# A change to a kernel

A Trainium2 kernel in raw Bass. Each change is traced through the code before it is run; then its result is given, and at the end why.

## The inputs

The reference program's inputs, by name, type and shape:

~~~text
x: float32 [4, 512, 512]
cond_2048: float32 [4, 512]
pos_BxS: int32 [4, 512]
mask_1x1xSxS_ff0: float32 [1, 1, 512, 512]
L0_cond_Wqkv: float32 [1536, 512]
L0_cond_q_bias: float32 [512]
L0_cond_v_bias: float32 [512]
L0_cond_scale_mul_log: float32 [1, 16, 1, 1]
L0_cond_Wproj: float32 [512, 512]
L0_cond_bproj: float32 [512]
L0_cond_Wada: float32 [3072, 512]
L0_cond_bada: float32 [3072]
L0_cond_Wfc1: float32 [2048, 512]
L0_cond_bfc1: float32 [2048]
L0_cond_Wfc2: float32 [512, 2048]
L0_cond_bfc2: float32 [512]
L1_cond_W_ada: float32 [1024, 512]
L1_cond_b_ada: float32 [1024]
L1_cond_Wq: float32 [512, 512]
L1_cond_Wkd: float32 [128, 512]
L1_cond_Wku: float32 [128, 128]
L1_cond_Wvu: float32 [128, 128]
L1_cond_Wo: float32 [512, 512]
L2_cond_ln1_w: float32 [512]
L2_cond_ln1_tw: float32 [512, 512]
L2_cond_ln2_w: float32 [512]
L2_cond_ln2_tw: float32 [512, 512]
L2_cond_Wq: float32 [512, 512]
L2_cond_Wk: float32 [64, 512]
L2_cond_Wv: float32 [64, 512]
L2_cond_Wo: float32 [512, 512]
L2_cond_Wg: float32 [2048, 512]
L2_cond_Wu: float32 [2048, 512]
L2_cond_Wd: float32 [512, 2048]
L3_cond_W1: float32 [8, 64, 256]
L3_cond_b1: float32 [8, 256]
L3_cond_W2: float32 [8, 256, 64]
L3_cond_b2: float32 [8, 64]
L3_cond_emb_W: float32 [512, 1024]
L3_cond_emb_b: float32 [1024]
L3_cond_ln_g: float32 [512]
L3_cond_ln_b: float32 [512]
L3_cond_out_W: float32 [512, 512]
L3_cond_out_b: float32 [512]
~~~

## The kernel

This version passes the check below. Parts that the changes do not touch are left out, as marked.

~~~python
from contextlib import ExitStack
import numpy as np
import concourse.bass as bass
from concourse import mybir
F32 = mybir.dt.float32
F32R = mybir.dt.float32r
I32 = mybir.dt.int32
ALU = mybir.AluOpType
ACT = mybir.ActivationFunctionType
AX = mybir.AxisListType
P = 128
B, T, C = 4, 512, 512
NT = T // P
# ... lines 14 to 18 left out
KB = 1024
# ... lines 20 to 26 left out
class Scope:
    def __init__(self, nc, ctx, tag):
        self.nc, self.ctx, self.tag, self.sems = nc, ctx, tag, []
    def sb(self, name, shape, dt=F32):
        return self.ctx.enter_context(self.nc.sbuf_tensor(f"{self.tag}_{name}", shape, dt))
    def room(self, R, name, shape, offset, dt=F32):
        return self.at(name, shape, dt, R.W0 + offset)
# ... lines 34 to 40 left out
    def runs(self):
        nums = sorted(s.num for s in self.sems)
        firsts = [n for n in nums if n - 1 not in nums]
        return [(n, next(m for m in range(n, nums[-1] + 2) if m not in nums)) for n in firsts]
# ... lines 45 to 70 left out
def modulation_products(pe, rows, g, w, ps):
    src = rows[:, 0 if g in MOD_COND else 1]
# ... lines 73 to 75 left out
def modulation_sums(pe, pick, rows, ps):
    for m in range(NK):
        mm = pe.matmul(ps[:, m * B:(m + 1) * B], rows[:, m * P:(m + 1) * P], pick[:], start=True, stop=True)
    return mm
def variances(v, x, mv, eps, rms):
    if rms:
        v.tensor_tensor(x, mv[:, :, 0], mv[:, :, 0], ALU.mult)
        v.drain()
        v.scalar_tensor_tensor(x, x, eps, mv[:, :, 1], ALU.add, ALU.add)
    else:
        v.tensor_scalar_add(x, mv[:, :, 1], eps)
    v.drain()
def inverse_deviations(v, R, i, first, last, eps, rms):
    part = slice(first, last)
    tiles = (R.rs4[:, 1, part], R.rs4[:, 0, part], R.rs4[:, 2, part], R.rs4[:, 3, part].bitcast(I32))
    if i == 0:
        v.drain()
        for n in range(first, last):
            v.bn_aggr(R.mv[:, n, :], R.st6[:, n, :])
        v.drain()
    if i == 1:
        variances(v, R.rs4[:, 0, part], R.mv[:, part], eps, rms)
        rsqrt_guess(v, *tiles)
    if i in (2, 3, 4):
        rsqrt_newton(v, *tiles)
# ... lines 101 to 115 left out
def condition(nc, R, D, weights):
    with ExitStack() as ctx:
        S = Scope(nc, ctx, "cond")
        NL0, NW = 4, 3
        groups = list(range(NL0)) + [NMOD, NMOD + 1]
        RING = 4
        wh, wl = weights
        w = S.sb("w", [P, RING, NK, C])
# ... lines 124 to 126 left out
        grow = S.room(R, "grow", [B, 4, C], 24 * KB)
        rows = S.sb("rows", [P, 2, C])
        pick = S.sb("pick", [P, B])
        c32 = S.sb("c32", [P, 1, NK, COLS])
        xn = S.room(R, "xn", [P, NT, C], 56 * KB)
# ... lines 132 to 136 left out
        red, cosr = (S.room(R, n, [P, B * NT, half], a * KB) for n, a in (("red", 18), ("cosr", 20)))
        cosF = S.room(R, "cosF", [P, B * NT, 2 * half], 64 * KB)
        sinS = S.room(R, "sinS", [P, B * NT, 2 * half], 68 * KB)
# ... lines 140 to 144 left out
        w_in = [S.sem(f"w_in{i}") for i in range(RING)]
# ... lines 146 to 152 left out
        with nc.Block() as block:
            @block.sync
            def _(sp):
                def modulation(i):
                    if i >= RING:
                        sp.wait_ge(mod_mm, i - RING + 1)
                    sp.dma_start(w[:, i % RING], D["wmod"][groups[i]]).then_inc(w_in[i % RING], 16)
# ... lines 160 to 192 left out
            def _(act):
                def rows_copy(g):
# ... lines 195 to 197 left out
                    act.activation(rows[:, g % 2, :], pm[g % 2][:], ACT.Copy).then_inc(mod_rows, 1)
                def split_hi(i):
                    act.wait_ge(chunk_in[i], 16)
                    act.activation(wh[:, i * GW:(i + 1) * GW], stage[:, i, :], ACT.Copy).then_inc(chunk_hi, 1)
# ... lines 202 to 227 left out
            def _(pe):
                def products(g):
                    pe.wait_ge(w_in[g % RING], 16 * (g // RING + 1))
                    if g >= 2:
                        pe.wait_ge(mod_rows, g - 1)
                    modulation_products(pe, c32, MOD_COND[0], w[:, g % RING], pm[g % 2]).then_inc(mod_mm, 1)
                def sums(g):
# ... lines 235 to 237 left out
                    if g < NL0:
                        mm = modulation_sums(pe, pick, rows[:, g % 2], ps[g % 2])
                    else:
                        mm = pe.matmul(ps[g % 2][0:B, :], pick[:], rows[:, g % 2, :], start=True, stop=True)
# ... lines 242 to 258 left out
            def _(v):
# ... lines 260 to 269 left out
                for i in range(5):
                    inverse_deviations(v, R, i, 0, NT, L0.eps, L0.rms)
# ... lines 272 to 306 left out
class Attn:
    def __init__(self, tag, D, NG, nk, eps, rms, scale, chunks_by_tile, masked, rope, gamma):
        self.tag, self.D, self.NG, self.nk, self.eps, self.rms = tag, D, NG, nk, eps, rms
# ... lines 310 to 317 left out
        self.U = NG * NT
        self.NO = 4 * D // P
        self.base = [sum(self.nkeys[q % NT] for q in range(u)) for u in range(self.U + 1)]
NG_KEYS, HALFB = 6, 64
FAR = NG_KEYS + HALFB
WIN = FAR + P
L0 = Attn("l0a", 32, 4, 4, 1e-6, False, 1.0, (4, 4, 4, 4), True, False, True)
L1 = Attn("l1a", 32, 4, 1, 1e-5, False, float(np.float32(1.0) / np.sqrt(np.float32(32.0))), (1, 2, 3, 4), True,
          True, False)
L2 = Attn("l2a", 64, 2, 1, 1e-6, True, 1.0, (4, 4, 4, 4), False, True, False)
class Next:
    def __init__(self, eps, rms, scale_g, shift_g, weights, tiles, nm):
        self.eps, self.rms, self.scale_g, self.shift_g = eps, rms, scale_g, shift_g
        self.weights, self.tiles, self.nm = weights, tiles, nm
def mlp_weights(R, tag, nm):
    shape = [P, 2, nm, NK * BLK]
    return (R.room(R, tag + "_stage", shape, 0), R.room(R, tag + "_wh", shape, 8 * nm * KB, F32R),
            R.room(R, tag + "_wl", shape, 16 * nm * KB, F32R))
def beyond(b):
    return isinstance(b, int) and b == B
def attention(nc, R, D, L, scale_g, shift_g, nxt, fetched=()):
    U, NG, QW, KW, SW, NO = L.U, L.NG, L.QW, L.KW, L.SW, L.NO
    QKW = QW + KW
    QKV = QW + KW + L.VW
    HD = L.D
    NTILE = 4 * U
    LAG = 6
    AHEAD = 2 if L is L0 else 1
    NP = 8
# ... lines 347 to 353 stand in the diff
    NS = 2 if is2 else 3
    VS = 2
    VALL = P if is1 else HD
    NSH = 2 if is0 else 1
    with ExitStack() as ctx:
        S = Scope(nc, ctx, L.tag)
        if is0:
            WCOLS = QKV_AT + NK * C
            o_wo = QKV_AT
        elif is1:
            o_kd, o_kv, o_wo = NK * C, NK * C + NK * P, NK * C + NK * P + 256
            WCOLS = o_wo + NK * C
        else:
            o_wo = NK * 640
            WCOLS = o_wo + NK * C
        wh_at = 0 if is0 else 16 * KB if is1 else 26 * KB
        wl_at = 32 * KB if is0 else wh_at + 4 * WCOLS if is1 else 50 * KB
        if is0:
            wh, wl = fetched
        else:
# ... lines 374 to 380 stand in the diff
        if not is0:
            rawv = S.sb("rawv", [P, NT, VALL])
        SL = 2 if is0 else 4
        stack = S.sb("stack", [P, NT, SL, NSH, SW], F32R)
        if not is0:
            kst = S.sb("kst", [P, NT, L.nks, SW], F32R)
        qT = S.sb("qT", [SW, 4, T], F32R)
        kT = S.sb("kT", [SW, 4 if is0 else 2 * L.nks, P + 3 * WIN if is1 else T], F32R)
# ... lines 389 to 395 stand in the diff
        rows_by = S.sb("rows_by", [P, 2, NT])
        mod = S.sb("mod", [P, 2, NK])
        nmin = S.sb("nmin", [P, NP])
        ssum = S.sb("ssum", [P, NP])
        rinv = S.sb("rinv", [P, NP])
        if is2:
            stage, = fetched
        elif is1:
            stage = prob[:, 0:8].rearrange("p s t -> p (s t)").rearrange("p (r w) -> p r w", w=WCH)
        NM = nxt.nm
        if NM:
            pre_stage, pre_wh, pre_wl = nxt.tiles
            pre_hi = S.sem("pre_hi")
        else:
            pre_stage, = nxt.tiles
        pre_in = S.sem("pre_in")
        if L.masked:
            mask = S.sb("mask", [P, NT, L.width[-1]])
        beat = S.sb("beat", [P, NP])
        if is0:
            qb = S.sb("qb", [P, C])
            G = S.sb("G", [P, C])
            bG = S.sb("bG", [P, C])
            nrm = S.sb("nrm", [P, 4, 4 * 8])
            sq = xn[:].rearrange("p r c -> p (r c)").rearrange("p (t w) -> p t w", w=QKW)
        if L.rope:
            NTAB = NT if is1 else B * NT
            cosF = S.sb("cosF", [P, NTAB, HD])
            sinS = S.sb("sinS", [P, NTAB, HD]) if is1 else S.room(R, "sinS", [P, NTAB, HD], 68 * KB)
            rot = S.sb("rot", [P, NT, QKW]) if is1 else S.room(R, "rot", [P, NT, QKW], 44 * KB)
        if is1:
# ... lines 427 to 431 left out
            VF = S.sb("VF", [P, VS, 3, L.VW])
            wmod = S.room(R, "wmod", [P, 2, NK, C], 0)
            shift = S.sb("shift", [P, NK, B])
            wmod_in = [S.sem(f"wmod_in{i}") for i in range(2)]
            rows = S.room(R, "rows", [P, C], tail_at + 16 * KB)
# ... lines 437 to 442 left out
        psT = [S.ps(f"psT{i}", [P, 512]) for i in range(2)]
# ... lines 444 to 449 left out
        xn_done, lnT_done, hf_done, hT_done = (S.sem(n) for n in ("xn_done", "lnT_done", "hf_done", "hT_done"))
        proj_done, raw_done, st_done, kst_done = (S.sem(n) for n in ("proj_done", "raw_done", "st_done", "kst_done"))
        qT_mm, kT_mm, qT_done, kT_done = (S.sem(n) for n in ("qT_mm", "kT_mm", "qT_done", "kT_done"))
        s_done, min_done, exp_done, rinv_done, p_done = (
            S.sem(n) for n in ("s_done", "min_done", "exp_done", "rinv_done", "p_done"))
        pT_mm, pT_done, pv_done, oh_done, ol_done = (
            S.sem(n) for n in ("pT_mm", "pT_done", "pv_done", "oh_done", "ol_done"))
        out_mm, out_done, g_in, xg_done = (S.sem(n) for n in ("out_mm", "out_done", "g_in", "xg_done"))
        ck_mm, ckh_done, ckl_done, v_mm, v_done = (
            S.sem(n) for n in ("ck_mm", "ckh_done", "ckl_done", "v_mm", "v_done"))
        chunks = split_chunks(WCOLS)
        WQ = C if is1 else 640
        EARLY = -(-o_wo // WCH)
        STACK_AT = (10, 11, 13, 14) if is0 else (10, 12, 13, 14)
        PROJ_AT = {n: (hg, t) for hg, at in ((2, (0, 2, 4, 11)), (3, (23, 24, 26, 27)), (4, (42, 43, 48, 49)),
                                             (5, (50, 51, 52, 57))) for t, n in enumerate(at)}
        V_AT = {n: (hg, t) for hg, at in ((1, (5, 6, 7, 8)), (2, (32, 33, 34, 35)), (3, (37, 38, 39, 40)),
                                          (4, (53, 54, 55, 56))) for t, n in enumerate(at)}
        MOD_AT = (20, 22, 36, 38)
        OUT_AT = (((9, 10), (17, 18), (19, 20), (21, 22)) if not is2 else
                  ((12, 12), (13, 13), (14, 14), (15, 15)))
        LAST_OUT = OUT_AT[-1][1]
        NRAW = NT if is0 else NT + 3 if is1 else NT + 2
        NSMALL = 1 if is0 else 4 if is1 else 2
        PRE = 0 if is1 else NT
        FETCHED = 2 if is2 else 0
# ... lines 476 to 484 stand in the diff
            return n - (NG - 2) * GS - NORM0
# ... lines 486 to 491 stand in the diff
            return w[:, off + k * n:off + (k + 1) * n]
        def jobs(n, first, more):
            hg, s = divmod(n, GS)
            todo = []
            if hg < NG:
                if is0 and n in PROJ_AT and (more or PROJ_AT[n][0] < NG):
                    todo.append(("proj", *PROJ_AT[n]))
                if is0 and n in V_AT and (more or V_AT[n][0] < NG):
                    todo.append(("v", *V_AT[n]))
                if not is0 and more and hg == NG - 1:
                    if 0 <= s - PROJ0 < NT:
                        todo.append(("proj", NG, s - PROJ0))
                    if 0 <= s - PROJ0 - NT < 2:
                        todo.append(("kv", NG, s - PROJ0 - NT))
                    if is1 and s - PROJ0 - NT == 2:
                        todo.append(("far", NG, 0))
            if is1 and first and n in MOD_AT:
                todo.append(("mod", 0, MOD_AT.index(n)))
            if is1 and first and n - 2 in MOD_AT:
                todo.append(("sum", 0, MOD_AT.index(n - 2)))
            if norm_step(n, more) in NORM_T:
                todo.append(("norm", 0, NORM_T.index(norm_step(n, more))))
            if more and is1 and hg == NG - 2 and s == NORM0 + NT + 2:
                todo.append(("ck", 0, 0))
            for x, at in enumerate(half for tile in OUT_AT for half in tile):
                if not first and n == at or n - NTILE == at:
# ... lines 518 to 535 left out
        def with_banks(todo, last=1, held=None):
            out = []
            for job in todo:
                if second(job):
                    last, held = held, None
                else:
                    last = 1 - (last if held is None else held)
                    held = last if job[0] in ("v", "out") else held
                out.append((job, last))
            return out, last, held
        def banked(first, more, last):
            bank, held, out = 1, None, []
            for n in range(NTILE + (LAST_OUT + 2 if last else 0)):
# ... lines 549 to 551 left out
        def steps(first, more):
            before = [] if first else [((kind, hg - NG, x), i) for (kind, hg, x), i in banked(first, True, False)[-1]]
            for n, todo in enumerate(banked(first, more, not more)):
                m = n - LAG
                yield n, todo, before, None if (first and m < 0) or m > NTILE + CL else m
                before = todo
        with nc.Block() as block:
            @block.sync
            def _(sp):
# ... lines 561 to 602 left out
                else:
                    if is2:
# ... lines 605 to 607 left out
            def _(pe):
                freed = {0: [], 1: []}
                def norm_transposes(bn, t, ps):
                    pe.wait_ge(xn_done, NT * bn - PRE + (t + 1))
                    for k in range(NK):
                        mm = pe.transpose(ps[:, k * P:(k + 1) * P], xn[:, t % XS, k * P:(k + 1) * P], R.ident[:])
# ... lines 614 to 674 left out
                def run(job, i, b, bn, bo):
# ... lines 676 to 688 left out
                    elif kind == "sum":
                        pe.wait_ge(mod_rows, x + 1)
                        modulation_sums(pe, pick, rows, psA[i]).then_inc(mod_sum, 1)
# ... lines 692 to 721 left out
                def scores(b, n, first):
# ... lines 723 to 731 left out
                    if n >= since(n) or not first:
                        pe.wait_ge(min_done, b * NTILE + (n - since(n) + 1))
# ... lines 734 to 744 left out
                def pT_copied(b, m):
                    return pT_done, NTILE * b + (m + 1)
                def transposes(b, m, first):
                    if not (first and m < 2):
                        pe.wait_ge(*pT_copied(b, m - 2))
                    pe.wait_ge(p_done, b * NTILE + (m + 1))
                    qt = m // 4 % NT
                    for c in range(L.parts[qt]):
                        k0 = (FAR if qt and c == 0 else 0) if is1 else c * P
                        mm = pe.transpose(psT[m % 2][:, c * P:(c + 1) * P], prob[:, m % NP, k0:k0 + P], R.ident[:])
                    mm.then_inc(pT_mm, 1)
                def weigh(b, u, first):
                    hg, qt = divmod(u % U, NT)
                    pe.wait_ge(*pT_copied(b, 4 * u + 3))
                    if qt == 0:
                        pe.wait_ge(v_done, (b * NG + (u // NT + 1)) * (2 if is0 else 1))
                    if qt == 0 and not (first and u == 0):
                        pe.wait_ge(oh_done, b * NG * NO + u // NT * NO)
                        pe.wait_ge(ol_done, b * NG * NO + u // NT * NO)
                    nk = L.parts[qt]
                    for c in range(nk):
                        for j in range(4):
                            o, row = divmod(j * HD, P)
                            v0 = j * HD if L.nk == 4 else 0
                            if is1 and c == 1:
                                v, rows = VF[0:FAR, hg % VS, qt - 1, :], FAR
# ... lines 771 to 777 stand in the diff
                    q_k = [(qT_done, 4 * NG * b + 4), (kT_done, L.nks * (NG * b + 1))]
                    freed[0], freed[1] = q_k, q_k
                    for n, todo, _, m in steps(first, more):
                        if m is not None and m % 4 == CL and not (first and m == CL):
                            weigh(b, m // 4 - 1, first)
                        if n + AHEAD < NTILE:
                            scores(b, n + AHEAD, first)
                        elif more and n < NTILE:
                            scores(b + 1, n + AHEAD - NTILE, False)
                        if m is not None and m < NTILE:
                            transposes(b, m, first)
                        for job, i in todo:
                            run(job, i, b, b + 1, b - 1 if n < NTILE else b)
                for n, (job, i) in enumerate(with_banks(START)[0]):
                    if n == NT - PRE and not is0:
                        pe.wait_ge(w_lo, 1 if is1 else EARLY)
                    if is1 and n == 2 * NT:
                        pe.wait_ge(w_lo, EARLY)
                    run(job, i, 0, 0, 0)
                for n in range(AHEAD):
                    scores(0, n, True)
                batch(0, True, True)
                with pe.Fori(1, B - 1) as b:
                    batch(b, False, True)
                batch(B - 1, False, False)
            @block.scalar
            def _(act):
                def norm_evacuate(bn, t, ps):
                    act.wait_ge(lnT_done, NT * bn - PRE + (t + 1))
                    for k in range(NK):
                        bias = R.zero[:] if (nxt.rms if beyond(bn) else L.rms) else mod[:, 1, k:k + 1]
                        op = act.activation(xn[:, t % XS, k * P:(k + 1) * P], ps[:, k * P:(k + 1) * P], ACT.Identity,
                                            bias=bias, scale=mod[:, 0, k:k + 1])
                    op.then_inc(hf_done, 1)
                def raw_copy(b, hg, t, ps, start):
# ... lines 813 to 820 left out
                    if is0:
                        act.activation(raw[:, t, hg % 2, :], ps[:, 0:QKW], ACT.Copy).then_inc(raw_done, 1)
                    else:
                        act.activation(raw[:, t, :, 0:QW], ps[:].rearrange("p (g w) -> p g w", w=QW), ACT.Copy,
                                       scale=0.125 if is2 else 1.0).then_inc(raw_done, 1)
                def kv_copy(b, hg, i, ps, start):
# ... lines 827 to 832 left out
                    if is1:
                        for n in range(2):
                            act.activation(raw[:, 2 * i + n, :, QW:QKW],
                                           src[:, n, 0:VALL].rearrange("p (g d) -> p g d", d=HD), ACT.Copy)
                    else:
                        for n in range(NG):
                            act.activation(raw[:, tt, n, QW:QKW], src[:, :, 0:VALL], ACT.Copy)
                    act.activation(rawv[:, tt, :], src[:, :, VALL:2 * VALL], ACT.Copy).then_inc(raw_done, 1)
                def far_copy(far, ps):
                    act.activation(far[:, :, 0:NG_KEYS], ps[:, None, 0:NG_KEYS * HALFB:HALFB].to_broadcast(
                        [P, 3, NG_KEYS]), ACT.Copy)
                    act.activation(far[:, :, NG_KEYS:FAR],
                                   ps[:, HALFB:HALFB + 3 * P].rearrange("p (q c) -> p q c", c=P)[:, :, 0:HALFB],
                                   ACT.Copy)
                def k_copy(slot, ps):
                    act.activation(kT[:, slot, 0:P], ps[0:SW, 0:P], ACT.Copy)
                    for q in range(3):
                        w0 = P + q * WIN
                        act.activation(kT[:, slot, w0:w0 + NG_KEYS], ps[0:SW, 0:NG_KEYS * HALFB:HALFB], ACT.Copy)
                        op = act.activation(kT[:, slot, w0 + NG_KEYS:w0 + WIN],
                                            ps[0:SW, q * P + HALFB:q * P + HALFB + HALFB + P], ACT.Copy)
                    return op
                def v_copy(b, hg):
# ... lines 856 to 858 left out
                    if is1:
                        act.activation(VF[0:FAR, hg % VS], farv[0:FAR, :, c0:c0 + HD], ACT.Copy)
                    act.activation(V[:, hg % VS], rawv[:, :, c0:c0 + HD], ACT.Copy).then_inc(v_done, 1)
                def run(job, i, b, bn, start=False):
# ... lines 863 to 866 left out
                    elif kind == "mod":
# ... lines 868 to 870 left out
                        act.activation(rows[:], psA[i][:], ACT.Copy).then_inc(mod_rows, 1)
                    elif kind == "ck":
                        act.wait_ge(ck_mm, bn + 1)
                        far_copy(farh, psA[i])
                        act.activation(ckh[:], psA[i][:], ACT.Copy).then_inc(ckh_done, 1)
                    elif kind == "proj":
                        raw_copy(b, hg, x, psA[i], start)
                    elif kind == "v" and second(job):
                        act.wait_ge(v_mm, 2 * g + (x // 2 + 1))
                        act.activation(V[:, hg % VS, x - 1:x + 1, :],
                                       psA[i][:, 0:2 * P].rearrange("p (t c) -> p t c", t=2),
                                       ACT.Copy).then_inc(v_done, 1)
                    elif kind == "kv":
                        kv_copy(b, hg, x, psA[i], start)
                    elif kind == "far":
                        act.wait_ge(proj_done, NRAW * (b + (1 if hg == NG else 0)) + NRAW)
                        act.activation(farv[0:FAR], psA[i][0:FAR, 0:3 * P].rearrange("p (q c) -> p q c", c=P),
                                       ACT.Copy).then_inc(raw_done, 1)
                    elif kind == "k":
                        slot = x if is0 else hg % 2 * L.nks + x
                        act.wait_ge(kT_mm, L.nks * g + (x + 1))
                        if is1:
                            k_copy(slot, psA[i]).then_inc(kT_done, 1)
                        else:
                            act.activation(kT[:, slot, :], psA[i][0:SW, :], ACT.Copy).then_inc(kT_done, 1)
                    elif kind == "q":
                        act.wait_ge(qT_mm, 4 * g + (x + 1))
                        act.activation(qT[:, x, :], psA[i][0:SW, :], ACT.Copy).then_inc(qT_done, 1)
                def exps(b, n):
                    w = L.width[n // 4 % NT]
                    act.wait_ge(min_done, b * NTILE + (n + 1))
                    src = prob[:, n % NP, :]
                    act.activation(prob[:, n % NP, 0:w], src[:, 0:w], ACT.Exp, bias=nmin[:, n % NP:n % NP + 1],
                                   scale=-1.0,
                                   accum_out=ssum[:, n % NP:n % NP + 1]).then_inc(exp_done, 1)
                def pT_copy(b, m, first):
                    u, j = divmod(m, 4)
                    w = P * L.parts[u % NT]
# ... lines 909 to 917 stand in the diff
                        k = hg % NG * NO + o
                        bias = R.vb[:, k:k + 1] if is0 else R.zero[:]
                        act.activation(oTh[:, k, :], psO[o][:], ACT.Identity, bias=bias).then_inc(oh_done, 1)
                def batch(b, first, more):
                    for n, _, todo, m in steps(first, more):
                        copy = m is not None and m - CL < NTILE and not (first and m < CL)
                        if copy and (m - CL) % 4 > 0:
                            pT_copy(b, m - CL, first)
                        if n < NTILE:
                            exps(b, n)
                        if copy and (m - CL) % 4 == 0:
                            pT_copy(b, m - CL, first)
                        if is0 and first and 0 <= n - PIECE_AT < NPIECES:
                            o, w, i, at = PIECES[n - PIECE_AT]
                            act.wait_ge(w_in[i], 16)
                            if o == QKV_AT:
                                act.wait_ge(R.rows_out, 16)
                            act.activation(wh[:, o:o + w], late[i][:, at:at + w], ACT.Copy).then_inc(w_hi, 1)
                        if is0 and first and n == GS + LAG + 1:
                            act.wait_ge(w_lo, NPIECES)
                        if n % GS == LAG + 1 and n <= NTILE + LAG + 1 and not (first and n == LAG + 1):
                            o_copy(b, n // GS - 1)
                        for job, i in todo:
                            run(job, i, b, b + 1)
                        if not is0 and n % GS == VCP and (n // GS < NG - 1 or more and n // GS == NG - 1):
                            v_copy(b, n // GS + 1)
                def split_hi(some):
                    for i in some:
# ... lines 946 to 948 left out
                        act.activation(wh[:, o:o + n], stage[:, i % 2, 0:n], ACT.Copy).then_inc(w_hi, 1)
                if not is0:
                    split_hi(range(EARLY) if is2 else [0])
                for n, (job, i) in enumerate(with_banks(START)[0]):
                    if n == 2 and EARLY > 1 and is1:
                        split_hi([1])
                    if n == NT and not is0:
                        split_hi(range(min(EARLY, 2), len(chunks)))
                    run(job, i, 0, 0, True)
                if not is0:
                    v_copy(0, 0)
                batch(0, True, True)
                with act.Fori(1, B - 1) as b:
                    batch(b, False, True)
                batch(B - 1, False, False)
                if NM:
                    act.wait_ge(pre_in, 16)
                    if is2:
                        act.wait_ge(proj_done, NRAW * B)
                        act.wait_ge(st_done, 4 * NG * B)
                    for m in range(NM):
                        act.activation(pre_wh[:, 0, m, :], pre_stage[:, 0, m, :], ACT.Copy).then_inc(pre_hi, 1)
            @block.vector
            def _(v):
                def rows_of(b):
                    return 0 if beyond(b) else b * NT
                def tile_stats(n):
                    v.bn_stats(R.st6[:, n, :], R.X[:, n, :])
                def statistics(i, first, last, eps, rms):
# ... lines 978 to 985 stand in the diff
                    at = 0 if beyond(b) else b
                    v.tensor_copy(rows_by[:, 0, :], R.rs4[:, 1, bass.ds(at * NT, NT)])
                    if not rms:
                        v.tensor_copy(rows_by[:, 1, :], R.mv[:, bass.ds(at * NT, NT), 0])
                    v.tensor_copy(mod[:, 0, :], R.M[:, gain, :, bass.ds(at, 1)].rearrange("p k o -> p (k o)"))
                    if not rms:
                        v.tensor_copy(mod[:, 1, :], R.M[:, bias, :, bass.ds(at, 1)].rearrange("p k o -> p (k o)"))
                    v.drain()
                def rows_of(b):
                    return 0 if beyond(b) else b * NT
                def norm_rows(b, t):
                    if nxt.rms if beyond(b) else L.rms:
                        v.tensor_scalar_mul(xn[:, t % XS, :], R.X[:, rows_of(b) + t, :],
                                            rows_by[:, 0, t:t + 1]).then_inc(xn_done, 1)
                    else:
                        v.tensor_scalar(xn[:, t % XS, :], R.X[:, rows_of(b) + t, :], rows_by[:, 1, t:t + 1],
                                        rows_by[:, 0, t:t + 1], ALU.subtract, ALU.mult).then_inc(xn_done, 1)
                def norm_split(b, t, start=False):
                    tok = slice(t * P, (t + 1) * P)
                    hf = xn[:, t % XS, :].rearrange("p (k q) -> p k q", q=P)
                    if is0 and t == 0 and not start:
                        v.wait_ge(v_mm, 2 * NG * b)
                    v.wait_ge(hf_done, NT * b - PRE + (t + 1))
                    v.tensor_copy(hTh[:, :, tok], hf)
                    v.drain()
                    v.tensor_tensor(hTl[:, :, tok], hf, f32(hTh[:, :, tok]), ALU.subtract).then_inc(hT_done, 1)
# ... lines 1012 to 1069 left out
                def stack_head(b, hg, j, start=False):
# ... lines 1071 to 1073 left out
                    if is0:
                        src = of_group(hg).rearrange("p t (s j d) -> p t s j d", s=2, d=HD)[:, :, :, j, :]
                        part = stack[:, :, j % SL].rearrange("p t s (a d) -> p t (s a) d", d=HD)
                        v.tensor_copy(part[:, :, 0:4:3, :], src)
                        v.tensor_copy(part[:, :, 2:5:2, :], src)
                        v.drain()
                        v.tensor_tensor(part[:, :, 1:6:4, :], src, f32(part[:, :, 0:4:3, :]),
                                        ALU.subtract).then_inc(st_done, 1)
                    else:
                        src = of_group(hg)[:, :, j * HD:(j + 1) * HD]
                        part = stack[:, :, j % SL, 0, :]
                        v.tensor_copy(part[:, :, 0:HD], src)
                        if is1:
                            v.tensor_copy(part[:, :, 2 * HD:3 * HD], src)
                        v.drain()
                        v.tensor_tensor(part[:, :, HD:2 * HD], src, f32(part[:, :, 0:HD]),
                                        ALU.subtract).then_inc(st_done, 1)
                def stack_k(b, hg, start=False):
# ... lines 1092 to 1096 left out
                    for i, part in hi:
                        v.tensor_copy(kst[:, :, i, part * HD:(part + 1) * HD], src)
                    v.drain()
                    for i, part in lo:
                        op = v.tensor_tensor(kst[:, :, i, part * HD:(part + 1) * HD], src,
# ... lines 1102 to 1125 left out
                def minima(b, n, first):
                    qt = n // 4 % NT
                    w = L.width[qt]
                    v.wait_ge(s_done, b * NTILE + (n + 1))
                    if not (first and n < NP):
                        v.wait_ge(pT_mm, b * NTILE + (n - NP + 1))
# ... lines 1132 to 1136 left out
                def inverse_sums(b, u):
                    v.wait_ge(exp_done, b * NTILE + (4 * u + 4))
                    s0 = 4 * u % NP
                    v.reciprocal(rinv[:, s0:s0 + 4], ssum[:, s0:s0 + 4]).then_inc(rinv_done, 1)
                def o_rest(b, hg):
                    for o in range(NO):
                        k = hg % NG * NO + o
                        v.wait_ge(oh_done, b * NG * NO + (hg * NO + o + 1))
                        bias = R.vb[:, k:k + 1] if is0 else R.zero[:]
                        v.scalar_tensor_tensor(oTl[:, k, :], psO[o][:], bias, f32(oTh[:, k, :]), ALU.add,
                                               ALU.subtract).then_inc(ol_done, 1)
                def residual(bo, t, ps):
                    v.wait_ge(out_mm, NT * bo + (t + 1))
                    x = R.X[:, bo * NT + t, :]
                    if is0:
                        if t == 0:
                            v.wait_ge(xg_done, bo + 1)
                        v.tensor_tensor(xn[:, t % XS, :], ps[:], G[:], ALU.mult)
                        v.drain()
                        v.tensor_tensor(x, x, xn[:, t % XS, :], ALU.add).then_inc(out_done, 1)
                    else:
                        v.tensor_tensor(x, ps[:], x, ALU.add).then_inc(out_done, 1)
                def prepare(b, s, hg):
                    if is0:
                        p = s - (2 if hg == NG else 0)
                        if p == 1:
                            qk_bias(b, hg)
                        if p == 2:
# ... lines 1165 to 1178 stand in the diff
                            rope_half(b, hg, s - 1)
                        if s in (3, 4):
                            rope_cosines(b, hg, 2 * (s - 3), 2)
                        if s in (5, 6):
                            rope_add(hg, 2 * (s - 5), 2)
                        if s == 7:
                            stack_k(b, hg)
                    elif is2:
                        if s == 6:
                            rope_half(b, hg, 0)
                            rope_half(b, hg, 1)
                        if s == 7:
                            rope_cosines(b, hg)
                        if s == 9:
                            rope_add(hg)
                        if s == 10:
                            stack_k(b, hg)
                    else:
                        first_half, second_half, cos, add = (6, 7, 8, 9) if hg == NG else (1, 3, 5, 7)
                        if s == first_half:
                            rope_half(b, hg, 0)
                        if s == second_half:
                            rope_half(b, hg, 1)
                        if s == cos:
                            rope_cosines(b, hg)
                        if s == add:
                            rope_add(hg)
                        if s == 10:
                            stack_k(b, hg)
                    if s in (STACK_AT):
                        stack_head(b, hg, STACK_AT.index(s))
                def batch(b, first, more):
                    for n, _, todo, m in steps(first, more):
                        hg, s = divmod(n, GS)
                        if n < NTILE:
                            minima(b, n, first)
                        if n % 4 == 0 and n <= NTILE and not (first and n == 0):
                            inverse_sums(b, n // 4 - 1)
                        if hg < NG and (more or hg < NG - 1):
                            prepare(b, s, hg + 1)
                        if is0 and first and 0 <= n - PIECE_AT - 1 < NPIECES:
                            o, w, i, at = PIECES[n - PIECE_AT - 1]
                            v.wait_ge(w_hi, n - PIECE_AT)
                            v.tensor_tensor(wl[:, o:o + w], late[i][:, at:at + w], f32(wh[:, o:o + w]),
                                            ALU.subtract).then_inc(w_lo, 1)
                        if is0 and first and n == FIRST_AT:
                            v.wait_ge(R.x_in, 16 * (B - 1))
                        if first:
                            statistics(n - FIRST_AT, FIRST_TILE, B * NT, L.eps, L.rms)
# ... lines 1228 to 1234 stand in the diff
                        if x + 1 in NORM_T:
                            norm_rows(bn, NORM_T.index(x + 1))
                        if s == LAG + 2 and n <= NTILE + LAG + 2 and not (first and n == LAG + 2):
                            o_rest(b, hg - 1)
                        if NM and n == NTILE + LAG + 2:
                            for m in range(NM):
                                v.wait_ge(pre_hi, m + 1)
                                v.tensor_tensor(pre_wl[:, 0, m, :], pre_stage[:, 0, m, :], f32(pre_wh[:, 0, m, :]),
                                                ALU.subtract)
                        for job, i in todo:
                            run(job, i, b, b + 1, b - 1 if n <= NTILE else b)
                    v.drain()
                if is0:
                    v.wait_ge(small_in, 16 * NSMALL)
                if is1:
                    v.wait_ge(small_in, 16 * NSMALL)
                    for t in range(NT):
                        tile_stats(t)
                    for i in range(5):
                        inverse_deviations(v, R, i, 0, NT, L.eps, L.rms)
                    norm_factors(0)
                    norm_rows(0, 0)
                    norm_rows(0, 1)
                def split_lo(some):
                    for i in some:
                        o, n = chunks[i]
# ... lines 1261 to 1263 left out
                if is2:
# ... lines 1265 to 1306 left out
            def _(pool):
                if is1:
                    padded_rows(pool, R, c32, c32_zero, c32_done)
                def batch(b):
                    for u in range(U):
                        pool.wait_ge(rinv_done, b * U + (u + 1))
# ... lines 1313 to 1321 left out
                        if is0 and u >= U - 4:
                            if u == U - 4:
                                pool.wait_ge(g_in, 32 * (b + 1))
                            x = R.X[:, b * NT + (u - (U - 4)), :]
                            add = pool.tensor_tensor(x, x, bG[:], ALU.add)
                            if u == U - 1:
# ... lines 1328 to 1356 left out
def mlp(nc, R, D, tag, swiglu, eps, scale_g, shift_g, weights):
# ... lines 1358 to 1361 left out
    with ExitStack() as ctx:
        S = Scope(nc, ctx, tag)
# ... lines 1364 to 1370 left out
        xn = S.sb("xn", [P, NT, C]) if swiglu else S.room(R, "xn", [P, NT, C], 48 * KB)
        st6, mv, rs4 = R.st6, R.mv, R.rs4
        if not swiglu:
            b1c = S.sb("b1c", [P, 2 * MT])
            G = S.sb("G", [P, B, C])
            share = S.room(R, "share", [P, NT, C], 56 * KB)
            b1 = S.sb("b1", [P, HID // P])
            wmod = S.room(R, "wmod", [P, NK, C], 64 * KB)
            bG = wmod
            rows = S.sb("rows", [P, C])
# ... lines 1381 to 1398 left out
        with nc.Block() as block:
# ... lines 1400 to 1421 left out
            def _(pe):
# ... lines 1423 to 1480 left out
                def sums(n):
# ... lines 1482 to 1484 left out
                    modulation_sums(pe, pick, rows, psM[1]).then_inc(mod_sum, 1)
# ... lines 1486 to 1496 left out
            def _(act):
                def split_hi(par, m, count):
                    if not (isinstance(count, int) and count == 0):
                        act.wait_ge(w_in[par], count)
                    act.activation(wh[:, par, m, :], stage[:, par, m, :], ACT.Copy).then_inc(w_hi, 1)
# ... lines 1502 to 1513 left out
                def body(i, more, first=False):
                    if not swiglu:
                        act.drain()
                        act.activation(b1c[:], b1[:, bass.ds(i * (2 * MT), 2 * MT)], ACT.Copy)
# ... lines 1518 to 1546 left out
                def rows_copy(n):
                    act.wait_ge(mod_mm, n + 1)
                    act.activation(rows[:], psM[0][:], ACT.Copy).then_inc(mod_rows, 1)
# ... lines 1550 to 1558 left out
            def _(v):
# ... lines 1560 to 1564 left out
                def norm_scales():
# ... lines 1566 to 1569 left out
                    variances(v, rs4[:, 0, late], mv[:, late], eps, swiglu)
# ... lines 1571 to 1677 left out
def experts(nc, R, D):
# ... lines 1679 to 1685 left out
    with ExitStack() as ctx:
        S = Scope(nc, ctx, "l3")
        wh = S.room(R, "wh", [P, WCOLS], 24 * KB, F32R)
        wl = S.room(R, "wl", [P, WCOLS], 48 * KB, F32R)
        xs = S.sb("xs", [P, NT, E, 2, LAT], F32R)
        stage = S.room(R, "stage", [P, 2, WCH], 0)
        xT1 = S.room(R, "xT1", [P, E, T], 0, F32R)
# ... lines 1693 to 1719 left out
        def shared(first, last):
            seq = [] if first else [("z", k) for k in range(NK)]
            for e in range(HALF, E):
                seq += [] if first else [("o", e - HALF)]
                seq += [] if last else [("x", i) for i in X_AT.get(e, ())]
# ... lines 1725 to 1727 left out
        with nc.Block() as block:
# ... lines 1729 to 1743 left out
            def _(pe):
# ... lines 1745 to 1801 left out
                def batch(b, first, last, par):
                    banks = shared(first, last)
                    ring[:] = [(xT_done, b * E + (E - 1)), (xT_done, b * E + E)]
                    for e in range(E):
                        if e + 1 < E:
                            up(b, e + 1, par)
                        elif not last:
# ... lines 1809 to 1812 left out
                        if e >= HALF:
                            if not first:
                                out_projection(b - 1, e - HALF, banks["o", e - HALF])
                            if not last:
                                if e == min(X_AT):
                                    pe.wait_ge(xs_done, NT * (b + 2))
                                for i in X_AT.get(e, ()):
# ... lines 1820 to 1837 left out
            def _(act):
                for i, (o, n) in enumerate(chunks):
                    act.wait_ge(w_in[i % 2], 16 * (i // 2 + 1))
                    act.activation(wh[:, o:o + n], stage[:, i % 2, 0:n], ACT.Copy).then_inc(w_hi, 1)
                def x_copy(b, e, i, par):
                    act.wait_ge(xT_mm, b * E + (e + 1))
                    act.activation(xT[par][:, e, :], psX[i][:], ACT.Copy).then_inc(xT_done, 1)
# ... lines 1845 to 1859 left out
                def y_copy(b):
                    for t in range(NT):
                        act.wait_ge(yf_mm, NT * b + (t + 1))
                        act.activation(y[:, t, :], psY[t][:], ACT.Copy).then_inc(yc_done, 1)
                def batch(b, first, last, par):
                    banks = shared(first, last)
                    for e in range(E):
                        if e + 1 < E:
                            hidden(b, e + 1, first)
                        elif not last:
# ... lines 1870 to 1877 left out
                        if not last:
                            for i in X_AT.get(e, ()):
# ... lines 1880 to 1893 left out
            def _(v):
# ... lines 1895 to 1941 left out
                def batch(b, first, last):
                    banks = shared(first, last)
                    for e in range(E):
                        if e + 1 < E:
                            hidden_hi(b, e + 1, first)
                        elif not last:
# ... lines 1948 to 1957 left out
                        if 1 <= e <= NT and not last:
# ... lines 1959 to 1992 left out
def build(nc, D):
    with ExitStack() as ctx:
        R = Scope(nc, ctx, "res")
        R.X = R.sb("X", [P, B * NT, C])
        R.ident = R.sb("ident", [P, P])
        R.identr = R.sb("identr", [P, P], F32R)
        R.M = R.sb("M", [P, NMOD, NK, B])
        R.cT = R.sb("cT", [P, NK, B])
        R.sc = R.sb("sc", [P, NK, B])
        R.mb = R.sb("mb", [P, NMOD, NK])
        R.gb = R.sb("gb", [P, 2, NK])
        R.smB = R.sb("smB", [P, 16])
        R.vb = R.sb("vb", [P, NK])
        R.zero = R.sb("zero", [P, 1])
        R.hTh = R.sb("hTh", [P, NK, T], F32R)
        R.hTl = R.sb("hTl", [P, NK, T], F32R)
        R.st6 = R.sb("st6", [P, B * NT, 6])
        R.mv = R.sb("mv", [P, B * NT, 2])
        R.rs4 = R.sb("rs4", [P, 4, B * NT])
        R.sb("W", [P, ROOM // 4])
        R.W0 = nc.sbuf_base - ROOM
        R.x_in, R.tab_out, R.rows_out = (R.sem(n) for n in ("x_in", "tab_out", "rows_out"))
        cols = QKV_AT + NK * C
        w0a = (R.room(R, "l0a_wh", [P, cols], 0, F32R), R.room(R, "l0a_wl", [P, cols], 32 * KB, F32R))
        condition(nc, R, D, w0a)
        w0, w2 = mlp_weights(R, "l0m", 2), mlp_weights(R, "l2m", 3)
        stage2 = (R.room(R, "l2a_stage", [P, 2, WCH], 0),)
        attention(nc, R, D, L0, L0_SCALE1, L0_SHIFT1, Next(1e-6, False, L0_SCALE2, L0_SHIFT2, "l0m_w", w0, 2), w0a)
        mlp(nc, R, D, "l0m", False, 1e-6, L0_SCALE2, L0_SHIFT2, w0)
        attention(nc, R, D, L1, L1_SCALE, L1_SHIFT, Next(1e-6, True, L2_SCALE1, None, "l2a_w", stage2, 0))
# ... lines 2023 to 2032 left out
def layout(i):
# ... lines 2034 to 2084 left out
    for q in range(NT):
        rows, near = slice(q * P, (q + 1) * P), q * P - HALFB
        if q == 0:
            seen[rows, 0:P] = ~hidden[rows, 0:P]
        else:
            far = np.arange(NG_KEYS) * HALFB
            seen[rows, 0:NG_KEYS] = ~hidden[rows][:, far] & (far < near)
            seen[rows, NG_KEYS:WIN] = ~hidden[rows, near:near + HALFB + P]
# ... lines 2093 to 2110 left out
~~~

## The check

Each version is built for the chip and then run in the instruction-level simulator with its race detector on. The run must end, and the outputs must be finite and agree with the reference within bounds. A version can fail by a data race, a semaphore race, a deadlock, NaN or inf, wrong values, a read of memory that it has not written, or a refusal by the build. The simulator fills memory that was never written with NaN and refuses most reads of bytes that still belong to an earlier tile.

## Change 1, to the kernel above

~~~diff
--- before.py
+++ after.py
@@ -347,7 +347,7 @@
     CL = 1
     PROJ0 = 0
     NORM0 = 7 if L is L0 else LAG + 1
-    NORM_T = (0, 1, 3, 4) if L is L0 else (0, 1, 2, 3)
+    NORM_T = (0, 1, 2, 3) if L is L1 else (0, 1, 3, 4)
     VCP = max(LAG + 2, PROJ0 + NT + 3)
     GS = 4 * NT
     is0, is1, is2 = L is L0, L is L1, L is L2
@@ -374,7 +374,8 @@
             wh = S.room(R, "wh", [P, WCOLS], wh_at, F32R)
             wl = S.room(R, "wl", [P, WCOLS], wl_at, F32R)
         hTh, hTl = R.hTh, R.hTl
-        XS = 2 if is0 else NT
+        XS = NT if is1 else 2
+        RING = 4 if is0 else 8 if is1 else 6
         xn = S.sb("xn", [P, XS, C])
         NR = 2 if is0 else NG
         raw = S.room(R, "raw", [P, NT, NR, QKW], 16 * KB) if is2 else S.sb("raw", [P, NT, NR, QKW])
@@ -389,7 +390,8 @@
         V = S.sb("V", [P, VS, NT, L.VW])
         prob = S.sb("prob", [P, NP, T])
         tail_at = wl_at + 4 * WCOLS
-        PT = S.sb("PT", [P, 4, T]) if is2 else S.room(R, "PT", [P, 4, T], tail_at)
+        PT_shape = [P, RING, 2 * P if is1 else T]
+        PT = S.sb("PT", PT_shape) if is2 else S.room(R, "PT", PT_shape, tail_at)
         oTh = S.room(R, "oTh", [P, NK, T], tail_at + 8 * KB, F32R) if is1 else S.sb("oTh", [P, NK, T], F32R)
         oTl = S.sb("oTl", [P, NK, T], F32R)
         late = [S.at(f"late{i}", [P, NK * T], F32, nc.sbuf_base - (16 - 8 * i) * KB) for i in range(2)]
@@ -476,9 +478,10 @@
         PIECES = [(3 * GW + o, GW // 2, 0, o) for o in (0, GW // 2)] + [(QKV_AT + o, C, 1, o) for o in range(0, NK * C, C)]
         PIECE_AT, NPIECES = 4, len(PIECES) if is0 else len(chunks)
         FIRST_TILE = (B - 1) * NT if is2 else NT
-        FIRST_AT = NT * NT + 1 if is2 else 2
+        FIRST_AT = NT * NT + 2 if is2 else 2
         LAST_TILE = (B - 1) * NT
-        LAST_AT = 9 if is2 else 14
+        LAST_AT = 6 if is2 else 14
+        SMALL_AT = {0: (0,), 1: (1,), 4: (2,), 5: (3, 4)}
         def norm_step(n, more):
             if is2 and not more:
                 return n - GS - 11
@@ -486,6 +489,11 @@
         def s_bank(n):
             n = n % NTILE
             return NS - 2 if n == NTILE - 1 and NTILE % NS else n % NS
+        def slot(m):
+            return m % RING + (2 if m >= NTILE - NTILE % RING else 0)
+        def held_until(m):
+            last = next(k for k in range(m - 1, m - NTILE, -1) if slot(k % NTILE) == slot(m))
+            return last // 4 + 1
         def since(n):
             return next(d for d in range(1, NTILE) if s_bank(n - d) == s_bank(n))
         def w3(w, off, n, k):
@@ -771,7 +779,7 @@
                             else:
                                 v, rows = V[:, hg % VS, qt if is1 else c, v0:v0 + HD], P
                             mm = pe.matmul(psO[o][row:row + HD, qt * P:(qt + 1) * P],
-                                           v, PT[0:rows, j, c * P:(c + 1) * P],
+                                           v, PT[0:rows, slot(u % U * 4 + j), c * P:(c + 1) * P],
                                            start=(c == 0), stop=(c == nk - 1))
                     mm.then_inc(pv_done, 1)
                 def batch(b, first, more):
@@ -909,9 +917,9 @@
                     if is0 and first and m == 0:
                         act.wait_ge(R.tab_out, 32)
                     act.wait_ge(pT_mm, b * NTILE + (m + 1))
-                    if not (first and u == 0):
-                        act.wait_ge(pv_done, b * U + u)
-                    act.activation(PT[:, j, 0:w], psT[m % 2][:, 0:w], ACT.Copy).then_inc(pT_done, 1)
+                    if not (first and held_until(m) <= 0):
+                        act.wait_ge(pv_done, b * U + held_until(m))
+                    act.activation(PT[:, slot(m), 0:w], psT[m % 2][:, 0:w], ACT.Copy).then_inc(pT_done, 1)
                 def o_copy(b, hg):
                     act.wait_ge(pv_done, b * U + (hg + 1) * NT)
                     for o in range(NO):
@@ -978,8 +986,8 @@
                     if 0 <= i < last - first:
                         v.drain()
                         tile_stats(first + i)
-                    else:
-                        inverse_deviations(v, R, i - (last - first), first, last, eps, rms)
+                    for part in SMALL_AT.get(i - (last - first), ()):
+                        inverse_deviations(v, R, part, first, last, eps, rms)
                 def norm_factors(b):
                     rms, gain, bias = ((nxt.rms, nxt.scale_g, nxt.shift_g) if beyond(b) else
                                        (L.rms, scale_g, shift_g))
@@ -1165,14 +1173,13 @@
                             qk_squares(hg)
                         if p == 3:
                             qk_norms()
-                        if p == 4:
+                        if s == 6:
                             rsqrt_guess(v, *qk_tiles)
                             rsqrt_newton(v, *qk_tiles)
-                        if p == 5:
+                        if s == 7:
                             rsqrt_newton(v, *qk_tiles)
-                        if p == 6:
                             qk_factors(hg)
-                        if p == 7:
+                        if s == 9:
                             qk_scale(hg)
                     elif is2 and hg < NG:
                         if s in (1, 2):
@@ -1228,7 +1235,7 @@
                         if not more:
                             statistics(n - LAST_AT, 0, LAST_TILE, nxt.eps, nxt.rms)
                         bn, x = b + 1 if more else B, norm_step(n, more)
-                        if x == -2:
+                        if x == -1:
                             norm_factors(bn)
                         if x - 2 in NORM_T:
                             norm_split(bn, NORM_T.index(x - 2))
~~~

### Trace

1. The hunks, in order.
 - NORM_T: L2 moves to (0,1,3,4); L0 and L1 keep their values.
 - XS for L2 falls from 4 to 2. RING is new: 4 (L0), 8 (L1), 6 (L2).
 - PT becomes [P, RING, 256 or 512].
 - FIRST_AT for L2 goes 17→18 and LAST_AT 9→6; SMALL_AT spreads the inverse-deviation parts.
 - `slot` and `held_until` are new helpers.
 - `weigh` reads `PT[.., slot(u % U * 4 + j), ..]`.
 - `pT_copy` waits `pv_done` by `held_until(m)` and writes `PT[:, slot(m), ..]`.
 - `statistics` goes through SMALL_AT.
 - `prepare` for L0 moves the rsqrt, factor and scale steps.
 - norm_factors moves from x == -2 to x == -1.

2. L2's NORM_T with XS = 2: does norm_rows overwrite a live xn slot? With more, x = n-7. norm_rows run at x = -1, 0, 2, 3; PE norm jobs at n = 7, 8, 10, 11; norm_split at x = 2, 3, 5, 6. Slot 0 is rewritten for tile 2 at x = 2, after norm_split(0) in the same iteration, and that split waits `hf_done`, which follows the PE transposes. Slot 1 behaves the same at x = 3. PE's norm job for tile 2 at n = 10 finds norm_rows(2) issued at n = 9, so no cycle arises here.

3. Space and extents. L2's xn goes from 4·512·4 = 8 KiB to 4 KiB per partition, and PT from 8 KiB to 6·512·4 = 12 KiB: net zero. L1's PT is 8·256·4 = 8 KiB, unchanged in its room. L1's copy width is P times `L.parts`; the definition of parts is left out, but weigh uses only a far chunk and a near one, so 256 columns fit. L0's shape is unchanged.

4. Statistics timing. L2, first batch: tiles 12..15 at n = 18..21, then parts at n = 22, 23, 26 and 27, all below 32. L2, last batch: tiles 0..11 at n = 6..17. The residual jobs appear in todo at 12..15, and the vector engine runs `before`, so they run at n = 13..16; tile 8 is measured at n = 14, tile 11 at n = 17, each after its residual. The parts end at n = 23, and norm_factors runs at n-27 = -1, n = 26. For L0 and L1 the last batch ends its parts at n = 31, against norm_factors at n = 38. These rows are final before they are read.

5. norm_factors at x = -1 precedes norm_rows(0) in the same iteration. It ends with `v.drain()`, so rows_by is settled first.

6. L0's prepare. For hg == NG the guess stays at s = 6 and the scale at s = 9; for other groups they move later, to 6 and 9, still before STACK_AT's 10. qk_factors now follows a Newton step directly. The body of rsqrt_newton is left out. A similar pairing, Newton steps back to back and then norm_factors, already stands in L1's start, but qk_factors itself cannot be checked.

7. PT ring for L0 and L1. NTILE = 64 divides by 4 and by 8, so `slot` has no +2 part and Python's `%` gives a negative m the same slot as m + 64. L0: held_until(m) = (m-4)//4+1 = u, the old wait. L1: (m-8)//4+1 = u-1, which protects a slot's reader eight tiles back. Those two layers are consistent.

8. PT ring for L2: U = 8, NTILE = 32, RING = 6, and 32 % 6 = 2. Within 0..31: m = 24..29 get slots 0..5, m = 30 gets 2, m = 31 gets 3. In batch 0, copy 6 (slot 0) waits pv_done ≥ 0//4+1 = 1, and weigh(0) needs only copies 0..3. That is satisfied.

9. Does m go negative? `m = n - LAG`, and it becomes None below zero only for `first`. A batch that is not the last ends at n = 31, m = 25, where copy m-CL = 24 is issued. Copies 25..31 therefore happen in the next batch as m = -7..-1. pT_copy does not reduce m: its body runs from `u, j = divmod(m, 4)` straight into the hunk. So `slot(-7..-1)` = 5,0,1,2,3,4,5, whereas weigh's `u % U * 4 + j` expects tiles 25..31 in 1,2,3,4,5,2,3. The two sides disagree; at the least, heads would be permuted.

10. What does the wait do first? L2, b = 1. In batch 0 weigh ran at m = 5, 9, …, 25, so u = 0..5 and pv_done = 6; copies 0..24 give pT_done = 25.
 - n = 0, m = -6: copy -7, slot 5. The search tries k = -8 (tile 24, slot 0), then k = -9 (tile 23, slot 5). -9//4+1 = -2, so the wait is pv_done ≥ 8-2 = 6. It passes and pT_done becomes 26.
 - n = 1, m = -5: copy -6, slot 0. k = -7 (tile 25) is slot 1; k = -8 (tile 24) is slot 0. -8//4+1 = -1, so the wait is pv_done ≥ 7.
 - The seventh increment is weigh(1, -2), issued by PE at n = 3, m = -3, since -3//4-1 = -2. It waits `pT_copied(b, 4 * u + 3)`: pT_done ≥ 32 + (-5+1) = 28.
 - pT_done 27 and 28 come from copies -6 and -5, both at or behind ACT's stuck wait.

11. Can another increment break the cycle? The only printed increment of pv_done is weigh's `mm.then_inc(pv_done, 1)`, and of pT_done pT_copy's. ACT executes its queue in strict FIFO per the Trainium skill's PSUM page, so copy -5 cannot pass copy -6. PE cannot reach the increment ahead of its own wait. The old wait, b*U + u = 8-2 = 6, would have passed. The cycle therefore holds on every schedule.

12. Ranking. The slot mismatch of step 9 would give wrong values, but the consumer that would expose it, weigh(1, -2), never starts. No certain earlier fault was found in L0 or L1; step 6 leaves only unseen lines. The forecast is a deadlock in the L2 attention at the start of batch 1: ACT waiting for pv_done 7 and PE for pT_done 28.

Verdict before the run: it deadlocks (chance of passing: 3 in 100).

### Result

The version deadlocked.

~~~text
DeadlockException: Deadlock detected!
simulate(): machine quiescent with 10 timeline(s) still parked — deadlock:
  Core 0: PE waits for ACT, ACT waits for PE.
  The program has branches, so an instruction said to be still to come may never run.
  Core 0: PE is stuck at I-18912 (RegisterAlu, just before kernel.py:762): l2a_pT_done (Sem121) is 26 and must be >= 27. ACT I-20694 (Activation, kernel.py:922) adds 1 on each pass of its loop, and ACT is stuck in that loop at I-20713; 70 more instructions would add to it.
  Core 0: ACT is stuck at I-20713 (Activation, kernel.py:922): l2a_pv_done (Sem120) is 6 and must be >= 7. PE I-18934 (Matmult, kernel.py:781) would add 1, but comes 20 instructions after I-18912, where PE is stuck; 17 more instructions would add to it.
  Core 0: SP is stuck at I-22512 (EventSemaphore, just before kernel.py:50): barrier_Pool_Activation_PE_DVE_SP_release (Sem97) is 0 and must be >= 1. PL I-22515 (EventSemaphore) would add 4, but comes 44 instructions after I-22445, where PL is stuck; 5 more instructions would add to it.
  Core 0: DVE is stuck
~~~

## Trying a fix

Steps 9 and 10 found it: `slot(m)` misplaces negative `m`, so ACT's copy -6 awaits l2a_pv_done 7 at 6. PE stops earlier than forecast: `transposes(1, -4)` needs l2a_pT_done 27 at 26. The DVE line is cut. `slot` must reduce `m` modulo NTILE, serving writer and wait.

~~~diff
--- before.py
+++ after.py
@@ -491,4 +491,5 @@
             return NS - 2 if n == NTILE - 1 and NTILE % NS else n % NS
         def slot(m):
+            m = m % NTILE
             return m % RING + (2 if m >= NTILE - NTILE % RING else 0)
         def held_until(m):
~~~

Copies -7 to -1 now use slots 1,2,3,4,5,2,3, as `weigh` reads them. Copies -7 to -3 wait for at most 6 and copies -2 and -1 for 7, which `weigh` supplies at n = 3 before they come. Copies 2 to 5 wait for 8, supplied at n = 7. L0 and L1 are unchanged, as is the space. The remaining risk is a second fault in L2's two-slot `xn` or later statistics, which batch 1 had not reached; it seems small. Chance of passing: 90 in 100.

The patched version passed the check.

The run confirms that one wrapped index for writer, reader and hold count ends the deadlock, and that L2's later batches pass the check; the patched version was not run on a chip. The patch cures the fault: it adds no order beyond what slot reuse needs, and keeps the six-slot ring and every other hunk. Those hunks ran only together, so none is proven alone.

## Why change 1 failed

The deciding rule comes from the code: the PT writer and its reader must compute one index, and the writer must wait for the reader of the tile that last held that slot. Before the change `divmod(m, 4)` gave a `j` from 0 to 3 and a floored `u` at negative m as well, so `PT[:, j, 0:w]` and the wait `b * U + u` stayed right across batches.

A chip would hang too: both waits are in the program, no other printed increment meets either, and the PSUM page of the Trainium skill calls ScalarE's queue strict FIFO.

The trace in hindsight. Step 10 decided it with ACT's wait at copy -6. Step 9's indices recount correctly.

Step 12 is false in "PE for pT_done 28": PE parks one iteration sooner, at n = 2, and the 28 of step 10 is a true value of a wait that is never reached. The cycle stands either way.

The slot mismatch of step 9 was not run to its effect; the patched version lacks it, since `slot` now wraps. Step 6 rested on left-out bodies; the patched version keeps those lines and passes.

To carry over. When a ring index is computed from a step number that runs negative across batches, and the ring length does not divide the steps per batch, evaluate the writer, the reader and the hold count at the negative steps. Follow every wait the other engine meets before the awaited increment.
